# A change to a kernel

A Trainium2 kernel in Tile for eight cores. Each change is traced through the code before it is run; then its result is given, and at the end why.

## The inputs

From the reference program:

~~~python
kernel_name = 'mk_xattn_ffn_d1_seqx_r2_09bacb'
~~~

The reference program's inputs, by name, type and shape, before any split over the cores:

~~~text
x: bfloat16 [2, 2048, 512]
ctx_1024: bfloat16 [2, 128, 512]
L0_xattn_Wq: bfloat16 [512, 512]
L0_xattn_bq: bfloat16 [512]
L0_xattn_Wk: bfloat16 [512, 512]
L0_xattn_bk: bfloat16 [512]
L0_xattn_Wv: bfloat16 [512, 512]
L0_xattn_bv: bfloat16 [512]
L0_xattn_Wo: bfloat16 [512, 512]
L0_xattn_bo: bfloat16 [512]
L0_ffn_router_w: bfloat16 [16, 512]
L0_ffn_correction_bias: bfloat16 [16]
L0_ffn_gate_w: bfloat16 [16, 512, 128]
L0_ffn_up_w: bfloat16 [16, 512, 128]
L0_ffn_down_w: bfloat16 [16, 128, 512]
L0_ffn_shared_gate_w: bfloat16 [1024, 512]
L0_ffn_shared_up_w: bfloat16 [1024, 512]
L0_ffn_shared_down_w: bfloat16 [512, 1024]
~~~

## The kernel

This version passes the check below.

~~~python
import numpy as np
import ml_dtypes
import concourse.bass as bass
from concourse import mybir
from concourse.libnrt import PhysicalAddress
from concourse.replica_groups import get_dma_mask_from_physical, logical_to_physical_core_id
F32 = mybir.dt.float32
BF = mybir.dt.bfloat16
ALU = mybir.AluOpType
ACTF = mybir.ActivationFunctionType
AX = mybir.AxisListType
L = 2048
SCALE = 0.25 / 512.0
EPS = 1e-5
def input_shard_spec():
    return {
        "x": ("core_a", ("core_b", "hbm"), None),
        "ctx_1024": ("core_a", None, None),
    }
def _constants():
    n = np.arange(L)
    h = np.zeros(L)
    odd = n % 2 == 1
    h[odd] = (2.0 / L) / np.tan(np.pi * n[odd] / L)
    q = np.arange(128)
    idx = (128 * np.arange(16)[None, :, None] + q[None, None, :] - q[:, None, None]) % L
    t = -h[idx].astype(np.float32)
    hi = t.astype(ml_dtypes.bfloat16)
    lo = (t - hi.astype(np.float32)).astype(ml_dtypes.bfloat16)
    hilb = np.stack([hi, lo], 1).reshape(128, 2 * 2048)
    sel = np.zeros((2, 80, 3, 48))
    for r in range(8):
        b, qq = divmod(r, 4)
        for m in range(2):
            for c in range(5):
                g = (4 * qq - 1 + m + c) % 16
                for v, i in enumerate((g, 15 - g, (16 - g) % 16)):
                    sel[b, 10 * r + 5 * m + c, v, i] += 1
                    sel[b, 10 * r + 5 * m + c, v, [16 + i, 32 + i]] += 1 - 2 * m
    sel = sel.reshape(2 * 80, 144).astype(np.float32)
    pick = np.zeros((4, 16, 5))
    for qq in range(4):
        for a in range(5):
            pick[qq, (4 * qq - 1 + a) % 16, a] = 1
    pick = pick.reshape(64, 5).astype(ml_dtypes.bfloat16)
    return hilb, sel, pick
def kernel(tc, ins, outs):
    nc = tc.nc
    out = outs[0]
    groups = [list(range(8))]
    hilb_np, sel_np, pick_np = _constants()
    hilb_d = nc.inline_tensor(hilb_np, name="c_hilb")
    sel_d = nc.inline_tensor(sel_np, name="c_sel")
    pick_d = nc.inline_tensor(pick_np, name="c_pick")
    gsk = nc.dram_tensor("gsk", [128 * 770], F32)
    combd = nc.dram_tensor("combd", [16, 512], BF)
    pid_sp = nc.sync.partition_id()
    V, A, P, G, SP = nc.vector, nc.scalar, nc.tensor, nc.gpsimd, nc.sync
    from contextlib import ExitStack
    with ExitStack() as es:
        es.enter_context(tc.manual_schedule())
        wp = es.enter_context(tc.sbuf_pool(name="wp", bufs=1))
        ps = es.enter_context(tc.psum_pool(name="ps", bufs=1))
        natcm = tc.sbuf_pool(name="nat", bufs=1)
        nat = natcm.__enter__()
        EARLY = {"sg_n", "su_n", "sd_n", "hilb", "sk", "wk_t", "wq_t", "wv_t", "wqT", "gsb", "wo_t", "x_t", "xT",
                 "rsb", "nmb", "ahi", "alo", "khi", "klo", "k32", "ctxT", "ctx_t", "prodb", "prod", "lnb", "vocT2", "bo_b", "xcT", "s32", "v32", "vT"}
        def T(shape, dt, name, **kw):
            return (nat if name in EARLY else wp).tile(shape, dt, name=name, **kw)
        def PS(name, dt=F32, cols=512, tag="t"):
            return ps.tile([128, cols], dt, name=name, tag=tag, bufs=4)
        anti = T([128, 128], BF, "anti")
        ident = T([128, 128], BF, "ident")
        ident32 = T([128, 128], F32, "ident32")
        onehot = T([128, 10, 10], F32, "onehot")
        blk = T([16, 16, 16], F32, "blk")
        inv512b = T([128, 128], BF, "inv512b")
        ones32 = T([128, 16], F32, "ones32")
        inv512 = T([128, 1], F32, "inv512")
        epsc = T([128, 1], F32, "epsc")
        warm = T([128, 512], BF, "warm", tag="wv")
        V.memset(warm[:], 0.0)
        V.memset(epsc[:], EPS)
        V.memset(inv512b[:], 1.0 / 512)
        V.memset(inv512[:], 1.0 / 512)
        V.memset(ones32[:], 1.0)
        def pat(t, pattern, base, mult):
            G.memset(t, 0.0)
            G.affine_select(out=t, in_=t, compare_op=ALU.not_equal, fill=1.0, base=base, pattern=pattern,
                            channel_multiplier=mult)
        pat(anti[:], [[1, 128]], -127, 1)
        pat(ident[:], [[-1, 128]], 0, 1)
        pat(ident32[:], [[-1, 128]], 0, 1)
        pat(blk[:], [[-1, 16], [0, 16]], 0, 1)
        G.memset(onehot[:], 0.0)
        for c in range(10):
            G.memset(onehot[:, c, c:c + 1], 1.0)
        gsb = T([128, 768], F32, "gsb")
        G.memset(gsb[:, 0:128], 0.0)
        G.memset(gsb[:, 640:768], 0.0)
        dT = T([10, 256], F32, "dT")
        G.memset(dT[:, 128:129], 0.0)
        A.preload_act_table_set("natural_log_exp_and_others")
        ctx_t = T([128, 512], BF, "ctx_t")
        SP.dma_start(out=ctx_t[:], in_=ins["ctx_1024"][0])
        wk_t = T([128, 4, 512], BF, "wk_t", tag="re")
        SP.dma_start(out=wk_t[:], in_=ins["L0_xattn_Wk"][:, :].rearrange("(p k) n -> p k n", p=128))
        wq_t = T([128, 4, 512], BF, "wq_t")
        SP.dma_start(out=wq_t[:], in_=ins["L0_xattn_Wq"][:, :].rearrange("(p k) n -> p k n", p=128))
        bkv = T([128, 2, 4], BF, "bkv")
        A.dma_start(out=bkv[:, 0, :], in_=ins["L0_xattn_bk"][:].rearrange("(p j) -> p j", j=4))
        x_t = T([128, 4, 512], BF, "x_t")
        SP.dma_start(out=x_t[:], in_=ins["x"][0].rearrange("(i p) c -> p i c", p=128))
        A.dma_start(out=bkv[:, 1, :], in_=ins["L0_xattn_bv"][:].rearrange("(p j) -> p j", j=4))
        bo_c = T([128, 4], BF, "bo_c")
        A.dma_start(out=bo_c[:], in_=ins["L0_xattn_bo"][:].rearrange("(p k) -> p k", k=4))
        rw_n = T([16, 512], BF, "rw_n")
        A.dma_start(out=rw_n[:], in_=ins["L0_ffn_router_w"][:, :])
        wv_t = T([128, 4, 512], BF, "wv_t")
        SP.dma_start(out=wv_t[:], in_=ins["L0_xattn_Wv"][:, :].rearrange("(p k) n -> p k n", p=128))
        bo_b = T([128, 512], BF, "bo_b")
        SP.dma_start(out=bo_b[:], in_=ins["L0_xattn_bo"][:].partition_broadcast(128))
        wo_t = T([128, 4, 512], BF, "wo_t")
        SP.dma_start(out=wo_t[:], in_=ins["L0_xattn_Wo"][:, :].rearrange("(p k) n -> p k n", p=128))
        hilb = T([128, 2, 16, 128], BF, "hilb")
        sg_n = T([128, 8, 512], BF, "sg_n")
        sg_v = ins["L0_ffn_shared_gate_w"][:, :].rearrange("(j q) c -> q j c", q=128)
        SP.dma_start(out=sg_n[:], in_=sg_v)
        sel = T([80, 3, 48], F32, "sel")
        SP.dma_start(out=sel[:].rearrange("r v c -> r (v c)"), in_=sel_d[bass.ds(pid_sp // 4 * 80, 80), :])
        pick = T([16, 5], BF, "pick")
        SP.dma_start(out=pick[:], in_=pick_d[bass.ds(pid_sp % 4 * 16, 16), :])
        cb_b = T([128, 16], BF, "cb_b")
        SP.dma_start(out=cb_b[:], in_=ins["L0_ffn_correction_bias"][:].partition_broadcast(128))
        su_n = T([128, 8, 512], BF, "su_n")
        sd_n = T([128, 4, 1024], BF, "sd_n")
        su_v = ins["L0_ffn_shared_up_w"][:, :].rearrange("(j q) c -> q j c", q=128)
        hilb_v = hilb_d[:, :].rearrange("p (h d r) -> p h d r", h=2, d=16)
        SP.dma_start(out=hilb[:, 0], in_=hilb_v[:, 0])
        def rsqrt(dst, var, name, n, scale=1.0):
            ln = T([128, n], F32, name, **({"tag": "rc"} if n == 512 else {}))
            A.activation(ln[:], var, ACTF.Ln, bias=epsc[:], scale=scale)
            A.activation(dst, ln[:], ACTF.Exp, scale=-0.5)
        def cols4(w, k, j):
            return w[:, k, :].rearrange("p (q j) -> p j q", j=4)[:, j, :]
        def csplit(w, k):
            return w.rearrange("t (p k) -> t k p", k=4)[:, k, :]
        sgT = T([128, 8, 4, 128], BF, "sgT")
        suT = T([128, 8, 4, 128], BF, "suT")
        sdT = T([128, 8, 512], BF, "sdT")
        def shared_batch(n, ev, tag="acc"):
            w, h = divmod(n, 4)
            pp = PS(f"p_s{n}", BF, 1024, tag=tag)
            for jj in range(2):
                for k in range(4):
                    o = 128 * (4 * jj + k)
                    j = 2 * h + jj
                    src = sd_n[:, k, 128 * j:128 * j + 128] if w == 2 else csplit((sg_n, su_n)[w][:, j, :], k)
                    P.transpose(pp[:, o:o + 128], src, ident[:])
            def evacuate(ev):
                if w == 2:
                    ev(sdT[:, 2 * h:2 * h + 2, :], pp[:].rearrange("p (j c) -> p j c", j=2))
                else:
                    ev((sgT, suT)[w][:, 2 * h:2 * h + 2], pp[:].rearrange("p (j k c) -> p j k c", j=2, k=4))
            if ev is None:
                return evacuate
            evacuate(ev)
        pwarm = PS("p_warm", tag="acc")
        for i in range(5):
            P.matmul(pwarm[:], warm[:, 0:128], warm[:], start=True, stop=True)
        p1 = PS("p_ctx", BF, 1024)
        for k in range(4):
            P.transpose(p1[:, 128 * k:128 * k + 128], csplit(ctx_t[:], k), anti[:])
        ctxT = T([128, 4, 128], BF, "ctxT")
        V.tensor_copy(ctxT[:], p1[:, 0:512].rearrange("p (k s) -> p k s", k=4))
        for i in range(4):
            P.matmul(pwarm[:, 0:256], warm[:, 0:128], warm[:, 0:256], start=True, stop=True)
        bkv32 = T([128, 2, 4], F32, "bkv32")
        V.tensor_copy(bkv32[:, 0], bkv[:, 0])
        pk = PS("p_k")
        for j in range(4):
            for k in range(4):
                P.matmul(pk[:, 128 * j:128 * j + 128], cols4(wk_t, k, j), ctxT[:, k, :], start=k == 0, stop=k == 3)
        k32 = T([128, 4, 128], F32, "k32", tag="ra")
        V.tensor_tensor(k32[:], pk[:].rearrange("p (j s) -> p j s", j=4),
                        bkv32[:, 0, :].unsqueeze(2).to_broadcast([128, 4, 128]), ALU.add)
        khi = T([128, 4, 128], BF, "khi")
        A.copy(khi[:], k32[:])
        klo = T([128, 4, 128], BF, "klo")
        V.tensor_tensor(klo[:], k32[:], khi[:], ALU.subtract)
        wqT = T([128, 4, 4, 128], BF, "wqT")
        for h in range(2):
            pw = PS(f"p_wq{h}", BF, 1024)
            for jj in range(2):
                for k in range(4):
                    o = 128 * (4 * jj + k)
                    P.transpose(pw[:, o:o + 128], cols4(wq_t, k, 2 * h + jj), ident[:])
            (A.copy, V.tensor_copy)[h](wqT[:, 2 * h:2 * h + 2], pw[:].rearrange("p (j k c) -> p j k c", j=2, k=4))
        xT = T([128, 4, 512], BF, "xT")
        st1 = T([128, 4, 6], F32, "st1")
        mv1 = T([128, 4, 2], F32, "mv1")
        for i in range(2):
            V.bn_stats(st1[:, i, :], x_t[:, i, :])
        for h in range(2):
            px = PS(f"p_x{h}", BF, 1024, tag="acc")
            for kk in range(2):
                for i in range(4):
                    o = 512 * kk + 128 * i
                    P.transpose(px[:, o:o + 128], csplit(x_t[:, i, :], 2 * h + kk), ident[:])
            A.copy(xT[:, 2 * h:2 * h + 2, :], px[:].rearrange("p (k t) -> p k t", k=2))
        for i in range(2, 4):
            V.bn_stats(st1[:, i, :], x_t[:, i, :])
        for i in range(4):
            V.bn_aggr(mv1[:, i, :], st1[:, i, :])
        nmean = T([128, 4], BF, "nmean")
        V.tensor_scalar(nmean[:], mv1[:, :, 0], -1.0, None, ALU.mult)
        rs1 = T([128, 4], F32, "rs1")
        pa = PS("p_a")
        for k in range(4):
            for j in range(4):
                P.matmul(pa[:, 128 * k:128 * k + 128], wqT[:, j, k, :], khi[:, j, :], start=j == 0, stop=False)
                P.matmul(pa[:, 128 * k:128 * k + 128], wqT[:, j, k, :], klo[:, j, :], start=False, stop=j == 3)
        rwc = T([16, 512], F32, "rwc", tag="rd")
        rsum = T([16, 2], F32, "rsum")
        A.activation(rwc[:], rw_n[:], ACTF.Identity, accum_out=rsum[:, 0:1])
        A.mul(rsum[:, 1:2], rsum[:, 0:1], -1.0 / 512)
        ahi = T([128, 4, 128], BF, "ahi")
        pav = pa[:].rearrange("p (k s) -> p k s", k=4)
        A.copy(ahi[:], pav)
        rsqrt(rs1[:], mv1[:, :, 1], "rs1l", 4)
        alo = T([128, 4, 128], BF, "alo")
        V.tensor_tensor(alo[:], pav, ahi[:], ALU.subtract)
        rs1h = T([128, 2, 4], BF, "rs1h")
        V.tensor_copy(rs1h[:, 0], rs1[:])
        V.tensor_tensor(rs1h[:, 1], rs1[:], rs1h[:, 0], ALU.subtract)
        asum32 = T([128, 128], F32, "asum32")
        V.tensor_reduce(asum32[:], pa[:].rearrange("p (k s) -> p s k", k=4), AX.X, ALU.add)
        asum = T([128, 128], BF, "asum")
        V.tensor_copy(asum[:], asum32[:])
        pv = PS("p_v", tag="acc")
        def values(j0, j1):
            for j in range(j0, j1):
                for k in range(4):
                    P.matmul(pv[:, 128 * j:128 * j + 128], cols4(wv_t, k, j), ctxT[:, k, :], start=k == 0, stop=k == 3)
        values(0, 2)
        A.activation(rwc[:], rw_n[:], ACTF.Identity, bias=rsum[:, 1:2])
        pgs = [PS(f"p_g{v}") for v in range(2)]
        halves = [slice(256 * v, 256 * v + 256) for v in range(2)]
        for v in range(2):
            for k in range(4):
                P.matmul(pgs[v][:, 0:256], ahi[:, k, :], xT[:, k, halves[v]], start=k == 0, stop=False)
        pmb = PS("p_mb", tag="acc")
        for i in range(4):
            P.matmul(pmb[:, 128 * i:128 * i + 128], nmean[:, i:i + 1].to_broadcast([128, 128]), ident[:], start=True, stop=True)
        nmb = T([128, 512], BF, "nmb")
        A.copy(nmb[:], pmb[:])
        prs = PS("p_rs", tag="acc")
        for i in range(4):
            for h in range(2):
                P.matmul(prs[:, 128 * i:128 * i + 128], rs1h[:, h, i:i + 1].to_broadcast([128, 128]), ident[:], start=h == 0, stop=h == 1)
        rsb = T([128, 512], F32, "rsb", tag="rc")
        A.copy(rsb[:], prs[:])
        gdst = gsk[0:128 * 768].rearrange("(s f) -> s f", f=768)
        for v in range(2):
            for k in range(4):
                P.matmul(pgs[v][:, 0:256], alo[:, k, :], xT[:, k, halves[v]], start=False, stop=False)
            P.matmul(pgs[v][:, 0:256], asum[:], nmb[:, halves[v]], start=False, stop=True)
            V.tensor_tensor(gsb[:, 128 + 256 * v:384 + 256 * v], pgs[v][:, 0:256], rsb[:, halves[v]], ALU.mult)
            SP.dma_start(out=gdst[:, 384 * v:384 * v + 384], in_=gsb[:, 384 * v:384 * v + 384])
        SP.dma_start(out=hilb[:, 1], in_=hilb_v[:, 1])
        sk = T([128, 2, 640], F32, "sk")
        SP.dma_start(out=sk[:, 0, :], in_=bass.AP(gsk, 127, [[767, 128], [1, 640]]))
        SP.dma_start(out=sk[:, 1, :], in_=bass.AP(gsk, 1, [[769, 128], [1, 640]]))
        xb = T([128, 4, 512], F32, "xb")
        for i in range(4):
            G.tensor_tensor(xb[:, i, :], x_t[:, i, :], bo_b[:], ALU.add)
        xcT = T([128, 4, 512], BF, "xcT", tag="re")
        for k in range(4):
            G.tensor_tensor(xcT[:, k, :], xT[:, k, :], nmb[:], ALU.add)
        SP.dma_start(out=su_n[:, 0:4], in_=su_v[:, 0:4])
        SP.dma_start(out=su_n[:, 4:8], in_=su_v[:, 4:8])
        ga, ua, da = [], [], []
        def load_experts(q, upto):
            es_ = slice(4 * q, 4 * q + 4)
            if len(ga) <= q:
                ga.append(T([128, 4, 4, 128], BF, f"ga{q}"))
                SP.dma_start(out=ga[q][:], in_=ins["L0_ffn_gate_w"][es_].rearrange("e (p k) h -> p e k h", p=128))
                ua.append(T([128, 4, 4, 128], BF, f"ua{q}"))
                SP.dma_start(out=ua[q][:], in_=ins["L0_ffn_up_w"][es_].rearrange("e (p k) h -> p e k h", p=128))
            if upto == 3:
                da.append(T([128, 4, 512], BF, f"da{q}"))
                SP.dma_start(out=da[q][:], in_=ins["L0_ffn_down_w"][es_].rearrange("e h c -> h e c"))
        V.tensor_copy(bkv32[:, 1], bkv[:, 1])
        values(2, 4)
        rwh = T([16, 2, 512], BF, "rwh")
        A.copy(rwh[:, 0], rwc[:])
        for n in range(3):
            shared_batch(n, A.copy)
        v32 = T([128, 4, 128], F32, "v32", tag="rb")
        V.tensor_tensor(v32[:], pv[:].rearrange("p (j s) -> p j s", j=4),
                        bkv32[:, 1, :].unsqueeze(2).to_broadcast([128, 4, 128]), ALU.add)
        vT = T([128, 2, 4, 128], BF, "vT")
        V.tensor_copy(vT[:, 0], v32[:])
        V.tensor_tensor(vT[:, 1], v32[:], vT[:, 0], ALU.subtract)
        V.tensor_tensor(rwh[:, 1], rwc[:], rwh[:, 0], ALU.subtract)
        pvo = PS("p_vo", tag="acc")
        for h in range(2):
            for j in range(4):
                P.matmul(pvo[:], vT[:, h, j, :], wo_t[:, j, :], start=h == 0 and j == 0, stop=h == 1 and j == 3)
        prw = PS("p_rw", BF, 1024, tag="acc")
        for h in range(2):
            for k in range(4):
                P.transpose(prw[:, 64 * h + 16 * k:64 * h + 16 * k + 16], csplit(rwh[:, h, :], k), ident[0:16, 0:16])
        rwT = T([128, 2, 4, 16], BF, "rwT")
        A.copy(rwT[:].rearrange("p h k e -> p (h k e)"), prw[:, 0:128])
        st2 = T([128, 4, 6], F32, "st2")
        mv2 = T([128, 4, 2], F32, "mv2")
        def xb_stats(i0, i1):
            for i in range(i0, i1):
                V.bn_stats(st2[:, i, :], xb[:, i, :])
        xb_stats(0, 2)
        vst = T([128, 6], F32, "vst")
        vmv = T([128, 2], F32, "vmv")
        V.bn_stats(vst[:], pvo[:])
        V.bn_aggr(vmv[:], vst[:])
        voc = T([128, 512], BF, "voc")
        vocl = T([128, 512], BF, "vocl")
        V.tensor_scalar(voc[:], pvo[:], vmv[:, 0:1], None, ALU.subtract)
        V.scalar_tensor_tensor(vocl[:], pvo[:], vmv[:, 0:1], voc[:], ALU.subtract, ALU.subtract)
        shared_batch(3, A.copy)
        vo = T([128, 512], BF, "vo", tag="wv")
        A.copy(vo[:], pvo[:])
        xb_stats(2, 4)
        for i in range(4):
            V.bn_aggr(mv2[:, i, :], st2[:, i, :])
        plog = PS("p_log")
        plv = plog[:, 0:64].rearrange("p (i e) -> p i e", i=4)
        for h in range(2):
            for k in range(4):
                P.matmul(plv, bo_c[:, k:k + 1].to_broadcast([128, 128]),
                         rwT[:, h, k, :].unsqueeze(1).to_broadcast([128, 4, 16]), start=h == 0 and k == 0, stop=False)
        for i in range(4):
            for h in range(2):
                for k in range(4):
                    P.matmul(plog[:, 16 * i:16 * i + 16], xT[:, k, 128 * i:128 * i + 128], rwT[:, h, k, :], start=False, stop=False)
        pd = PS("p_d")
        for c in range(10):
            o = 128 * (c % 5)
            P.matmul(pd[0:10, 0:128], onehot[:, c, :], sk[:, c // 5, o:o + 128], start=c == 0, stop=c == 9)
        V.tensor_copy(dT[:, 0:128], pd[0:10, 0:128])
        V.tensor_copy(dT[:, 129:256], pd[0:10, 127:0:-1])
        pvt = PS("p_vt", BF, 1024, tag="acc")
        for h in range(2):
            for k in range(4):
                P.transpose(pvt[:, 512 * h + 128 * k:512 * h + 128 * k + 128], csplit((voc, vocl)[h][:], k), ident[:])
        vocT2 = T([128, 2, 4, 128], BF, "vocT2")
        A.mul(vocT2[:, 0].rearrange("p k s -> p (k s)"), pvt[:, 0:512], 2.0)
        V.tensor_scalar(vocT2[:, 1].rearrange("p k s -> p (k s)"), pvt[:, 512:1024], 2.0, None, ALU.mult)
        shared_batch(4, A.copy)
        shared_batch(5, A.copy)
        hl = [(h, g, k) for (h, g) in ((0, 0), (0, 1), (1, 0)) for k in range(4)]
        def value_products():
            pq = PS("p_q", tag="acc")
            pgq = PS("p_gq")
            for n, (h, g, k) in enumerate(hl):
                P.matmul(pq[:, 0:128], vocT2[:, h, k, :], vocT2[:, g, k, :], start=n == 0, stop=n == 11)
            for h in range(2):
                for k in range(4):
                    P.matmul(pq[:, 128:129], vocT2[:, h, k, :], bo_c[:, k:k + 1], start=h == 0 and k == 0, stop=h == 1 and k == 3)
            for n, (h, g, k) in enumerate(hl):
                P.matmul(pq[:, 144:160], vocT2[:, h, k, :], rwT[:, g, k, :], start=n == 0, stop=n == 11)
            for k in range(4):
                P.matmul(pgq[:], vocT2[:, 0, k, :], xT[:, k, :], start=k == 0, stop=False)
            return pq, pgq
        def value_tail(pq):
            qh = T([128, 2, 128], BF, "qh")
            V.tensor_scalar(qh[:, 0], pq[:, 0:128], 0.25, None, ALU.mult)
            V.scalar_tensor_tensor(qh[:, 1], pq[:, 0:128], 0.25, qh[:, 0], ALU.mult, ALU.subtract)
            vbo2 = T([128, 1], F32, "vbo2")
            V.tensor_copy(vbo2[:], pq[:, 128:129])
            vorw = T([128, 2, 16], BF, "vorw")
            V.tensor_scalar(vorw[:, 0], pq[:, 144:160], 0.5, None, ALU.mult)
            V.scalar_tensor_tensor(vorw[:, 1], pq[:, 144:160], 0.5, vorw[:, 0], ALU.mult, ALU.subtract)
            return qh, vbo2, vorw
        dall = T([80, 256], F32, "dall")
        with tc.collective(replica_groups=groups, shared_outs=[dall[:]], sems=1) as cc:
            (recv,) = cc.sems
            inc = cc.remote_dma_broadcast_einops(dall[:], dT[:], remote_sem=recv, repeat="R p c -> S (R p) c")
            cc.wait_inc(recv, inc, acquire=[dall[:]])
        bst = T([128, 6], F32, "bst")
        bmv = T([128, 2], F32, "bmv")
        V.bn_stats(bst[:], bo_b[:])
        V.bn_aggr(bmv[:], bst[:])
        mv2h = T([128, 2, 4], BF, "mv2h")
        V.tensor_copy(mv2h[:, 0], mv2[:, :, 1])
        V.tensor_tensor(mv2h[:, 1], mv2[:, :, 1], mv2h[:, 0], ALU.subtract)
        boc = T([128, 4], F32, "boc")
        V.tensor_scalar(boc[:], bo_c[:], bmv[:, 0:1], None, ALU.subtract)
        gate = T([1, 4], F32, "gate")
        SP.dma_start(out=gate[:], in_=dall[0:1, 0:4])
        SP.dma_start(out=sd_n[:], in_=ins["L0_ffn_shared_down_w"][:, :].rearrange("(m p) h -> p m h", p=128))
        load_experts(0, 2)
        def keep_warm(n):
            pw_ = PS("p_keep", tag="acc")
            for _ in range(n):
                P.matmul(pw_[:], ident[:], xcT[:, 0, :], start=True, stop=True)
        zf = T([128, 2, 32], BF, "zf")
        pz, py = PS("p_z"), PS("p_y")
        for (t, o, c0, c1) in ((pz, 0, 16, 48), (py, 32, 0, 16)):
            for n, (v, lo, wd) in enumerate(((0, 0, 128), (2, 0, 1), (1, 128, 128))):
                P.matmul(t[0:wd, o:o + c1 - c0], dall[:, lo:lo + wd], sel[:, v, c0:c1], start=n == 0, stop=n == 2 and t is pz)
        V.tensor_copy(zf[:, 0], pz[:, 0:32])
        V.tensor_tensor(zf[:, 1], pz[:, 0:32], zf[:, 0], ALU.subtract)
        keep_warm(1)
        for d in range(16):
            P.matmul(py[:, 32:48], hilb[:, 1, d, :], zf[:, 0, 16 - d:32 - d], start=False, stop=False)
        for d in range(16):
            P.matmul(py[:, 0:32].rearrange("p (h i) -> p h i", h=2), hilb[:, 0, d, :], zf[:, :, 16 - d:32 - d], start=False, stop=d == 15)
        keep_warm(1)
        corr = T([128, 16], F32, "corr")
        V.tensor_reduce(corr[:], py[:, 0:48].rearrange("p (h i) -> p i h", h=3), AX.X, ALU.add)
        pc = PS("p_c")
        pyv = pc[0:16, 0:128]
        P.transpose(pyv, corr[:], ident32[:])
        cT = T([16, 128], F32, "cT")
        NEG = -3.0e38
        cand = T([16, 16], F32, "cand")
        tmp1 = T([16, 128], F32, "tmp1")
        V.max(cand[:, 0:8], pyv)
        V.match_replace(tmp1[:], cand[:, 0:8], pyv, NEG)
        V.max(cand[:, 8:16], tmp1[:])
        cb = T([16, 16, 16], F32, "cb")
        V.tensor_tensor(cb[:], cand[:].unsqueeze(1).to_broadcast([16, 16, 16]), blk[:], ALU.mult)
        shared_batch(6, A.copy)
        A.copy(cT[:], pyv)
        shared_batch(7, V.tensor_copy)
        keep_warm(1)
        pt = PS("p_t")
        P.matmul(pt[0:16, 0:256], ones32[0:16, 0:16], cb[:].rearrange("p a b -> p (a b)"), start=True, stop=True)
        v16 = T([16, 16], F32, "v16")
        tmp2 = T([16, 256], F32, "tmp2")
        nmx = T([16, 1], F32, "nmx")
        e15 = T([16, 15], F32, "e15")
        den = T([16, 1], F32, "den")
        eall = T([16, 128], F32, "eall")
        rden = T([16, 1], F32, "rden")
        wsel = T([16, 128], F32, "wsel")
        wbf = T([16, 2, 128], BF, "wbf")
        pq, pgq = value_products()
        V.max(v16[:, 0:8], pt[0:16, 0:256])
        V.match_replace(tmp2[:], v16[:, 0:8], pt[0:16, 0:256], NEG)
        V.tensor_scalar(nmx[:], v16[:, 0:1], -SCALE, None, ALU.mult)
        V.max(v16[:, 8:16], tmp2[:])
        A.activation(eall[:], cT[:], ACTF.Exp, bias=nmx[:], scale=SCALE)
        A.activation(e15[:], v16[:, 0:15], ACTF.Exp, bias=nmx[:], scale=SCALE, accum_out=den[:])
        V.scalar_tensor_tensor(wsel[:], cT[:], v16[:, 14:15], eall[:], ALU.is_ge, ALU.mult)
        V.reciprocal(rden[:], den[:])
        V.tensor_scalar(wbf[:, 0], wsel[:], rden[:], None, ALU.mult)
        V.scalar_tensor_tensor(wbf[:, 1], wsel[:], rden[:], wbf[:, 0], ALU.mult, ALU.subtract)
        w1 = T([1, 2, 640], BF, "w1")
        for h in range(2):
            pwa, pwb = PS(f"p_wa{h}", tag="t" if h == 0 else "acc"), PS(f"p_wb{h}", tag="t" if h == 0 else "acc")
            for a in range(5):
                dst = pwa[0:1, 128 * a:128 * a + 128] if a < 3 else pwb[0:1, 128 * a - 384:128 * a - 256]
                P.matmul(dst, pick[:, a:a + 1], wbf[:, h], start=True, stop=True)
            V.tensor_copy(w1[:, h, 0:384], pwa[0:1, 0:384])
            A.copy(w1[:, h, 384:640], pwb[0:1, 0:256])
        sTf = T([128, 2, 512], BF, "sTf")
        sT, sTl = sTf[:, 0], sTf[:, 1]
        w1a = w1[:]
        for h in range(2):
            (SP, A)[h].dma_start(out=sTf[:, h], in_=bass.AP(w1a.tensor, w1a.offset + 640 * h + 1, [[w1a.ap[0][0], 1], [1, 128], [1, 512]]))
        qh, vbo2, vorw = value_tail(pq)
        load_experts(0, 3)
        for q in range(1, 4):
            load_experts(q, 3)
        for k in range(4):
            P.matmul(pgq[:], vocT2[:, 1, k, :], xT[:, k, :], start=False, stop=False)
        pe2 = PS("p_e2")
        for i in range(4):
            for h in range(2):
                P.matmul(pe2[:, 128 * i:128 * i + 128], mv2h[:, h, i:i + 1].to_broadcast([128, 128]), ident[:], start=i == 0 and h == 0, stop=False)
        shared_batch(8, A.copy)
        shared_batch(9, V.tensor_copy)
        P.matmul(pgq[:], qh[:, 0, :], sT, start=False, stop=False)
        P.matmul(pgq[:], qh[:, 1, :], sT, start=False, stop=False)
        px1 = [None] * 4
        def x1_mm(k):
            px1[k] = PS(f"p_x1{k}", tag="acc")
            P.matmul(px1[k][:], ident[:], xcT[:, k, :], start=True, stop=False)
            P.matmul(px1[k][:], csplit(voc[:], k), sT, start=False, stop=True)
        x1_mm(3)
        P.matmul(pgq[:], qh[:, 0, :], sTl, start=False, stop=True)
        prodb = T([128, 512], BF, "prodb")
        prod = T([128, 512], F32, "prod", tag="rb")
        s32 = T([128, 512], F32, "s32", tag="ra")
        x1f = T([128, 512], F32, "x1f", tag="rd")
        V.scalar_tensor_tensor(prodb[:], pgq[:], vbo2[:], sT, ALU.add, ALU.mult)
        G.tensor_tensor(s32[:], sT, sTl, ALU.add)
        A.activation(x1f[:], px1[3][:], ACTF.Identity, bias=boc[:, 3:4])
        transpose10 = shared_batch(10, None, "t")
        P.matmul(pe2[:], inv512b[:], prodb[:], start=False, stop=True)
        transpose11 = shared_batch(11, None, "t")
        for k in range(3):
            x1_mm(k)
        rstdb = T([128, 512], F32, "rstdb")
        rsqrt(rstdb[:], pe2[:], "lnb", 512)
        transpose11(A.copy)
        A.preload_act_table_set("silu_and_others")
        V.scalar_tensor_tensor(prod[:], pgq[:], vbo2[:], s32[:], ALU.add, ALU.mult)
        prodh = T([128, 2, 512], BF, "prodh")
        V.tensor_copy(prodh[:, 0], prod[:])
        transpose10(V.tensor_copy)
        xhT = T([128, 4, 512], BF, "xhT")
        G.tensor_tensor(xhT[:, 3, :], x1f[:], rstdb[:], ALU.mult)
        for k in range(3):
            V.scalar_tensor_tensor(xhT[:, k, :], px1[k][:], boc[:, k:k + 1], rstdb[:], ALU.add, ALU.mult)
        G.tensor_tensor(prodh[:, 1], prod[:], prodh[:, 0], ALU.subtract)
        vcol = T([128, 4], F32, "vcol")
        rs2 = T([128, 4], F32, "rs2")
        mhalf = T([128, 4], F32, "mhalf")
        G.memset(mhalf[:], -0.5)
        def token_scale():
            for i in range(4):
                for n, (a, h) in enumerate(((sT, 0), (sT, 1), (sTl, 0))):
                    P.matmul(plog[:, 16 * i:16 * i + 16], a[:, 128 * i:128 * i + 128], vorw[:, h, :], start=False, stop=False)
            for i in range(4):
                for h in range(2):
                    P.matmul(plog[:, 64 + i:65 + i], prodh[:, h, 128 * i:128 * i + 128], inv512b[:, 0:1], start=False, stop=i == 3 and h == 1)
            V.tensor_tensor(vcol[:], plog[:, 64:68], mv2[:, :, 1], ALU.add)
            V.tensor_scalar(vcol[:], vcol[:], EPS, None, ALU.add)
            G.tensor_tensor(rs2[:], vcol[:], mhalf[:], ALU.pow)
        route = []
        def R(eng, fn, *a, **kw):
            route.append(lambda: getattr(eng, fn)(*a, **kw))
        lg = T([128, 4, 16], F32, "lg")
        th = T([128, 4, 16], F32, "th")
        sc = T([128, 4, 16], F32, "sc")
        R(V, "tensor_tensor", lg[:], plv, rs2[:].unsqueeze(2).to_broadcast([128, 4, 16]), ALU.mult)
        R(A, "activation", th[:], lg[:], ACTF.Tanh, scale=0.5)
        R(V, "tensor_scalar", sc[:], th[:], 0.5, 0.5, ALU.mult, ALU.add)
        cb32 = T([128, 16], F32, "cb32")
        R(V, "tensor_copy", cb32[:], cb_b[:])
        sb = T([128, 4, 16], F32, "sb")
        R(V, "tensor_tensor", sb[:], sc[:], cb32[:].unsqueeze(1).to_broadcast([128, 4, 16]), ALU.add)
        def second(src, n, name):
            v = src.rearrange("p n (a b) -> p n a b", a=2)
            mx = T([128, n, 2], F32, name + "mx")
            mn = T([128, n, 2], F32, name + "mn")
            R(V, "tensor_tensor", mx[:], v[:, :, :, 0], v[:, :, :, 1], ALU.max)
            R(V, "tensor_tensor", mn[:], v[:, :, :, 0], v[:, :, :, 1], ALU.min)
            t1 = T([128, n], F32, name + "t1")
            a = T([128, n], F32, name + "a")
            b = T([128, n], F32, name + "b")
            R(V, "tensor_tensor", t1[:], mx[:, :, 0], mx[:, :, 1], ALU.max)
            R(V, "tensor_tensor", a[:], mx[:, :, 0], mx[:, :, 1], ALU.min)
            R(V, "tensor_tensor", b[:], mn[:, :, 0], mn[:, :, 1], ALU.max)
            R(V, "tensor_tensor", a[:], a[:], b[:], ALU.max)
            return t1, a
        t1, t2 = second(sb[:].rearrange("p i (g e) -> p (i g) e", g=4), 16, "ra")
        gs = T([128, 16], F32, "gs")
        R(V, "tensor_tensor", gs[:], t1[:], t2[:], ALU.add)
        _, g2 = second(gs[:].rearrange("p (i g) -> p i g", g=4), 4, "rb")
        gm = T([128, 4, 4], F32, "gm")
        R(V, "tensor_tensor", gm[:], gs[:].rearrange("p (i g) -> p i g", g=4), g2[:].unsqueeze(2).to_broadcast([128, 4, 4]), ALU.is_ge)
        R(V, "tensor_scalar", gm[:], gm[:], -1.0, 1.0e30, ALU.add, ALU.mult)
        msk = T([128, 4, 16], F32, "msk")
        R(V, "tensor_tensor", msk[:].rearrange("p i (g e) -> p (i g) e", g=4), sb[:].rearrange("p i (g e) -> p (i g) e", g=4),
          gm[:].rearrange("p i g -> p (i g)").unsqueeze(2).to_broadcast([128, 16, 4]), ALU.add)
        m8 = T([128, 4, 8], F32, "m8")
        for i in range(4):
            R(V, "max", m8[:, i, :], msk[:, i, :])
        wv = T([128, 4, 16], F32, "wv")
        R(V, "tensor_tensor", wv[:], msk[:], m8[:, :, 3:4].to_broadcast([128, 4, 16]), ALU.is_ge)
        R(V, "tensor_tensor", wv[:], wv[:], sc[:], ALU.mult)
        ws = T([128, 4], F32, "ws")
        R(V, "tensor_reduce", ws[:], wv[:], AX.X, ALU.add)
        R(V, "tensor_scalar", ws[:], ws[:], 1e-20, None, ALU.add)
        R(V, "reciprocal", ws[:], ws[:])
        comb = T([128, 4, 16], F32, "comb")
        R(V, "tensor_tensor", comb[:], wv[:], ws[:].unsqueeze(2).to_broadcast([128, 4, 16]), ALU.mult)
        cmT = T([16, 512], BF, "cmT")
        state = {}
        def comb_out():
            pcm = PS("p_cm")
            for i in range(4):
                P.transpose(pcm[0:16, 128 * i:128 * i + 128], comb[:, i, :], ident32[:])
            A.copy(cmT[:], pcm[0:16, :])
            SP.dma_start(out=combd[:, :], in_=cmT[:])
            for q in range(2):
                SP.dma_start(out=cbb[:, 8 * q:8 * q + 8, :], in_=combd[8 * q:8 * q + 8, :].partition_broadcast(128))
        natcm.__exit__(None, None, None)
        lp = es.enter_context(tc.sbuf_pool(name="lp", bufs=1, reuse_waits="tile"))
        hp = es.enter_context(tc.sbuf_pool(name="hp", bufs=3, reuse_waits="tile"))
        cbb = lp.tile([128, 16, 512], BF, name="cbb")
        SPLIT = 12
        GROUPS = ((0, 256), (256, 384), (384, 512))
        work = [(n, 0, 512) for n in range(SPLIT)]
        for (a, b) in GROUPS:
            work += [(n, a, b) for n in range(SPLIT, 24)]
        PIECES = [(0, 256, 0, 512), (256, 384, 0, 512), (384, 512, 0, 256), (384, 512, 256, 512)]
        landed = [lp.tile([128, 7, (b - a) // 128, c1 - c0], BF, name=f"landed{a}_{c0}") for (a, b, c0, c1) in PIECES]
        def memsets():
            for t in landed:
                G.memset(t[:].rearrange("p r i c -> p (r i c)"), 0.0)
        acc = [PS(f"acc{i}", tag="acc") for i in range(4)]
        def weights(n):
            if n < 8:
                return sgT[:, n], suT[:, n], sdT[:, n, :]
            e = n - 8
            return ga[e // 4][:, e % 4], ua[e // 4][:, e % 4], da[e // 4][:, e % 4, :]
        def gate_up(idx):
            n, a, b = work[idx]
            w = b - a
            gw, uw, _ = weights(n)
            if w == 512:
                pgt, put = PS(f"pg{idx}"), PS(f"pu{idx}")
                pgt, put = pgt[:], put[:]
            else:
                pgu = PS(f"pgu{idx}")
                pgt, put = pgu[:, 0:w], pgu[:, 256:256 + w]
            order = [(pgt, gw, k) for k in range(4)] + [(put, uw, k) for k in range(4)]
            if idx == 0:
                order = [(t, m, k) for k in (0, 1, 3, 2) for (t, m) in ((pgt, gw), (put, uw))]
            for (t, m, k) in order:
                P.matmul(t, m[:, k, :], xhT[:, k, a:b], start=k == 0, stop=k == (2 if idx == 0 else 3))
            sl = hp.tile([128, 512], F32, name="sl")
            A.activation(sl[:, 0:w], pgt, ACTF.Silu)
            if a == 384:
                hh = hp.tile([128, 128], BF, name="hq", bufs=24 - SPLIT)
            else:
                hh = hp.tile([128, 512], BF, name="hh", bufs=4)
            if n < 8:
                V.tensor_tensor(hh[:, 0:w], put, sl[:, 0:w], ALU.mult)
            else:
                h0 = hp.tile([128, 512], BF, name="h0")
                V.tensor_tensor(h0[:, 0:w], put, sl[:, 0:w], ALU.mult)
                V.tensor_tensor(hh[:, 0:w], h0[:, 0:w], cbb[:, n - 8, a:b], ALU.mult)
            return hh
        of = out[:, :, :].rearrange("b (q i p) c -> p (b q) i c", i=4, p=128)
        def down(idx, hh):
            n, a, b = work[idx]
            dw = weights(n)[2]
            if a == 384:
                late.append((hh, dw))
                P.matmul(accl[0][:, 0:256], hh[:, 0:128], dw[:, 0:256], start=n == SPLIT, stop=n == 23)
                if n == 23:
                    send(2, [accl[0][:, 0:256]])
                    for m, (h, d) in enumerate(late):
                        P.matmul(accl[1][:, 0:256], h[:, 0:128], d[:, 256:512], start=m == 0, stop=m == len(late) - 1)
                    send(3, [accl[1][:, 0:256]])
                return
            for i in range(a // 128, b // 128):
                P.matmul(acc[i][:], hh[:, 128 * i - a:128 * i - a + 128], dw, start=n == 0, stop=n == 23 or (i == 3 and n == SPLIT - 1))
            if n == SPLIT - 1:
                V.tensor_tensor(xb[:, 3, :], acc[3][:], xb[:, 3, :], ALU.add)
                accl.append(PS("accl0", tag="acc"))
            if n == 23:
                send(0 if a == 0 else 1, [acc[i][:] for i in range(a // 128, b // 128)])
                if a == 256:
                    accl.append(PS("accl1", tag="acc"))
        late, accl = [], []
        def send(g, src):
            a, b, c0, c1 = PIECES[g]
            lo, hi, dst = a // 128, b // 128, landed[g]
            og = lp.tile([128, hi - lo, c1 - c0], BF, name=f"og{g}")
            for i in range(lo, hi):
                V.tensor_tensor(og[:, i - lo, :], src[i - lo], xb[:, i, c0:c1], ALU.add)
            for arm in tc.SwitchCoreId([mybir.EngineType.Pool], n=128):
                rank = arm.logical % 8
                phys = [logical_to_physical_core_id(arm.logical - rank + r, arm.node_id_4) % 128 for r in range(8)]
                masks = [get_dma_mask_from_physical(phys[r], phys[0]) for r in range(8)]
                home = PhysicalAddress.from_phys(phys[0], node_id=arm.node_id_4)
                if rank == 0:
                    cc.wait_entry_barrier(synchronizes=[dst[:]])
                    cc.wait_inc(cc.sems[g], sum(bin(m).count("1") for m in masks[1:]), acquire=[dst[:]])
                else:
                    cc.remote_dma(dst[:, rank - 1].rearrange("p i c -> p (i c)"), og[:].rearrange("p i c -> p (i c)"),
                                  remote_sem=cc.sems[g], pid=home.pnc, routing_id=home.rid, dma_engine_mask=masks[rank])
            for i in range(lo, hi):
                SP.dma_start(out=of[:, 0, i, c0:c1], in_=og[:, i - lo, :])
            for i in range(lo, hi):
                SP.dma_start(out=of[:, 1:8, i, c0:c1], in_=dst[:, :, i - lo, :])
        pending = [(0, gate_up(0))]
        token_scale()
        memsets()
        cc = es.enter_context(tc.collective(replica_groups=groups, shared_outs=[t[:] for t in landed], sems=len(landed)))
        ri = 0
        for idx in range(1, len(work)):
            for f in route[ri:ri + 10] if idx > 1 else ():
                f()
                ri += 1
            if idx == 2:
                for i in range(4):
                    P.matmul(acc[i][:], sT[:, 128 * i:128 * i + 128], vo[:], start=False, stop=False)
            if idx == 6:
                comb_out()
            pending.append((idx, gate_up(idx)))
            lag = 1 if work[idx][2] - work[idx][1] == 512 else 2
            while len(pending) > lag:
                down(*pending.pop(0))
        for one in pending:
            down(*one)
~~~

## The check

Each version is built for the chip and then run in the instruction-level simulator with its race detector on. The run must end, and the outputs must be finite and agree with the reference within bounds. A version can fail by a data race, a semaphore race, a deadlock, NaN or inf, wrong values, a read of memory that it has not written, or a refusal by the build. The simulator fills memory that was never written with NaN and refuses most reads of bytes that still belong to an earlier tile. Tile gives a tile its slot at its first write; tiles of one tag take their slots in the order in which the code first writes them, while other ready work may be reordered; a deadlock over slots is found when the kernel is built.

## Change 1, to the kernel above

~~~diff
--- before.py
+++ after.py
@@ -580,12 +580,22 @@
         comb = T([128, 4, 16], F32, "comb")
         R(V, "tensor_tensor", comb[:], wv[:], ws[:].unsqueeze(2).to_broadcast([128, 4, 16]), ALU.mult)
         cmT = T([16, 512], BF, "cmT")
+        cnt = T([1, 5, 16], F32, "cnt")
+        zrow = T([1, 128], BF, "zrow")
+        V.memset(zrow[:], 0.0)
+        used = T([1, 5, 16], mybir.dt.int32, "used")
         state = {}
         def comb_out():
-            pcm = PS("p_cm")
+            pcm, pcn = PS("p_cm"), PS("p_cn")
+            P.matmul(pcn[0:1, 0:64], ones32[:, 0:1], comb[:].rearrange("p i e -> p (i e)"), start=True, stop=True)
             for i in range(4):
                 P.transpose(pcm[0:16, 128 * i:128 * i + 128], comb[:, i, :], ident32[:])
             A.copy(cmT[:], pcm[0:16, :])
+            V.tensor_copy(cnt[:, 1:5], pcn[0:1, 0:64].rearrange("p (i e) -> p i e", i=4))
+            V.tensor_tensor(cnt[:, 1], cnt[:, 1], cnt[:, 2], ALU.add)
+            V.tensor_tensor(cnt[:, 0], cnt[:, 3], cnt[:, 4], ALU.add)
+            V.tensor_tensor(cnt[:, 0], cnt[:, 0], cnt[:, 1], ALU.add)
+            V.tensor_scalar(used[:], cnt[:], 0.0, None, ALU.is_gt)
             SP.dma_start(out=combd[:, :], in_=cmT[:])
             for q in range(2):
                 SP.dma_start(out=cbb[:, 8 * q:8 * q + 8, :], in_=combd[8 * q:8 * q + 8, :].partition_broadcast(128))
@@ -593,11 +603,14 @@
         lp = es.enter_context(tc.sbuf_pool(name="lp", bufs=1, reuse_waits="tile"))
         hp = es.enter_context(tc.sbuf_pool(name="hp", bufs=3, reuse_waits="tile"))
         cbb = lp.tile([128, 16, 512], BF, name="cbb")
-        SPLIT = 12
+        FIRST = list(range(7)) + [8 + e for e in range(5)]
+        REST = [8 + e for e in range(5, 16)] + [7]
         GROUPS = ((0, 256), (256, 384), (384, 512))
-        work = [(n, 0, 512) for n in range(SPLIT)]
+        ROWS = {(0, 512): 0, (0, 256): 1, (256, 384): 3, (384, 512): 4}
+        flags = {}
+        work = [(n, 0, 512) for n in FIRST]
         for (a, b) in GROUPS:
-            work += [(n, a, b) for n in range(SPLIT, 24)]
+            work += [(n, a, b) for n in REST]
         PIECES = [(0, 256, 0, 512), (256, 384, 0, 512), (384, 512, 0, 256), (384, 512, 256, 512)]
         landed = [lp.tile([128, 7, (b - a) // 128, c1 - c0], BF, name=f"landed{a}_{c0}") for (a, b, c0, c1) in PIECES]
         def memsets():
@@ -622,12 +635,24 @@
             order = [(pgt, gw, k) for k in range(4)] + [(put, uw, k) for k in range(4)]
             if idx == 0:
                 order = [(t, m, k) for k in (0, 1, 3, 2) for (t, m) in ((pgt, gw), (put, uw))]
-            for (t, m, k) in order:
-                P.matmul(t, m[:, k, :], xhT[:, k, a:b], start=k == 0, stop=k == (2 if idx == 0 else 3))
+            def products():
+                for (t, m, k) in order:
+                    P.matmul(t, m[:, k, :], xhT[:, k, a:b], start=k == 0, stop=k == (2 if idx == 0 else 3))
+            if n < 8:
+                products()
+            else:
+                flags[idx] = nc.values_load(used[0:1, ROWS[a, b], n - 8:n - 7], engines=[mybir.EngineType.PE], min_val=0, max_val=1,
+                                            skip_runtime_bounds_check_because="a comparison result, 0 or 1")
+                for arm in tc.Switch({mybir.EngineType.PE: flags[idx]}, n=2):
+                    if arm == 1:
+                        products()
+                    else:
+                        for t in (pgt, put):
+                            P.matmul(t, inv512b[0:1, :], xhT[0:1, 0, a:b], start=True, stop=True)
             sl = hp.tile([128, 512], F32, name="sl")
             A.activation(sl[:, 0:w], pgt, ACTF.Silu)
             if a == 384:
-                hh = hp.tile([128, 128], BF, name="hq", bufs=24 - SPLIT)
+                hh = hp.tile([128, 128], BF, name="hq", bufs=len(REST))
             else:
                 hh = hp.tile([128, 512], BF, name="hh", bufs=4)
             if n < 8:
@@ -639,27 +664,46 @@
             return hh
         of = out[:, :, :].rearrange("b (q i p) c -> p (b q) i c", i=4, p=128)
         def down(idx, hh):
+            if work[idx][0] < 8:
+                return contribute(idx, hh)
+            for arm in tc.Switch({mybir.EngineType.PE: flags[idx]}, n=2):
+                if arm == 1:
+                    contribute(idx, hh)
+        def contribute(idx, hh):
             n, a, b = work[idx]
             dw = weights(n)[2]
             if a == 384:
-                late.append((hh, dw))
-                P.matmul(accl[0][:, 0:256], hh[:, 0:128], dw[:, 0:256], start=n == SPLIT, stop=n == 23)
-                if n == 23:
-                    send(2, [accl[0][:, 0:256]])
-                    for m, (h, d) in enumerate(late):
-                        P.matmul(accl[1][:, 0:256], h[:, 0:128], d[:, 256:512], start=m == 0, stop=m == len(late) - 1)
-                    send(3, [accl[1][:, 0:256]])
-                return
-            for i in range(a // 128, b // 128):
-                P.matmul(acc[i][:], hh[:, 128 * i - a:128 * i - a + 128], dw, start=n == 0, stop=n == 23 or (i == 3 and n == SPLIT - 1))
-            if n == SPLIT - 1:
+                P.matmul(accl[0][:, 0:256], hh[:, 0:128], dw[:, 0:256], start=False, stop=n == REST[-1])
+            else:
+                for i in range(a // 128, b // 128):
+                    P.matmul(acc[i][:], hh[:, 128 * i - a:128 * i - a + 128], dw, start=n == 0,
+                             stop=n == REST[-1])
+        late, accl = [], []
+        def finish(idx, hh):
+            n, a, b = work[idx]
+            if a == 384:
+                late.append((idx, hh))
+            if idx == len(FIRST) - 1:
+                P.matmul(acc[3][:], sT[:, 384:512], vo[:], start=False, stop=True)
                 V.tensor_tensor(xb[:, 3, :], acc[3][:], xb[:, 3, :], ALU.add)
                 accl.append(PS("accl0", tag="acc"))
-            if n == 23:
+                P.matmul(accl[0][:, 0:256], zrow[:], xhT[0:1, 0, 0:256], start=True, stop=False)
+            if n == REST[-1] and a < 384:
                 send(0 if a == 0 else 1, [acc[i][:] for i in range(a // 128, b // 128)])
                 if a == 256:
                     accl.append(PS("accl1", tag="acc"))
-        late, accl = [], []
+                    P.matmul(accl[1][:, 0:256], zrow[:], xhT[0:1, 0, 0:256], start=True, stop=False)
+            if n == REST[-1] and a == 384:
+                send(2, [accl[0][:, 0:256]])
+                for (i, h) in late:
+                    dw = weights(work[i][0])[2]
+                    if i not in flags:
+                        P.matmul(accl[1][:, 0:256], h[:, 0:128], dw[:, 256:512], start=False, stop=True)
+                        continue
+                    for arm in tc.Switch({mybir.EngineType.PE: flags[i]}, n=2):
+                        if arm == 1:
+                            P.matmul(accl[1][:, 0:256], h[:, 0:128], dw[:, 256:512], start=False, stop=False)
+                send(3, [accl[1][:, 0:256]])
         def send(g, src):
             a, b, c0, c1 = PIECES[g]
             lo, hi, dst = a // 128, b // 128, landed[g]
@@ -687,17 +731,20 @@
         cc = es.enter_context(tc.collective(replica_groups=groups, shared_outs=[t[:] for t in landed], sems=len(landed)))
         ri = 0
         for idx in range(1, len(work)):
-            for f in route[ri:ri + 10] if idx > 1 else ():
+            for f in route[ri:ri + 15] if idx > 1 else ():
                 f()
                 ri += 1
             if idx == 2:
-                for i in range(4):
+                for i in range(3):
                     P.matmul(acc[i][:], sT[:, 128 * i:128 * i + 128], vo[:], start=False, stop=False)
-            if idx == 6:
+            if idx == 5:
                 comb_out()
             pending.append((idx, gate_up(idx)))
             lag = 1 if work[idx][2] - work[idx][1] == 512 else 2
             while len(pending) > lag:
-                down(*pending.pop(0))
+                one = pending.pop(0)
+                down(*one)
+                finish(*one)
         for one in pending:
             down(*one)
+            finish(*one)
~~~

### Trace

**1. Hunks in order.**
- New `wp` tiles `cnt` [1,5,16] F32, `zrow` [1,128] BF and `used` [1,5,16] int32. `comb_out` gains the PSUM tile `pcn` (tag `t`), one PE matmul, one VectorE copy, three adds and a compare.
- `SPLIT` becomes `FIRST` = 0..6, 8..12 and `REST` = 13..23, 7. `ROWS` and `flags` are new.
- `gate_up`: for n ≥ 8 a register is loaded on PE and a `tc.Switch` picks the real products or two one-row matmuls. The `hq` depth becomes `len(REST)`.
- `down`/`contribute`/`finish`: expert contributions are conditional; `accl[0]` and `accl[1]` are opened with a zero matmul; the `sT`·`vo` product for `acc[3]` moves into `finish`.
- Main loop: 15 route entries a trip, the `vo` product over `range(3)`, `comb_out` at idx 5.

**2. Counts and flags.** `comb` is [128, i, e], so `ones32[:, 0:1]` against 64 columns gives a [1,64] row of per-tile sums. Rows 1..4 of `cnt` receive the four token tiles. Row 1 then becomes tiles 0+1, row 0 becomes 2+3, and row 0 finally becomes all four. Rows 3 and 4 stay single tiles. `ROWS` asks for 0, 1, 3, 4, which are whole, 0:256, 256:384 and 384:512. The indices agree. Every element of `cnt` is written before `used` reads it. The weights are a sigmoid times a 0/1 mask, so a zero sum means a zero contribution. `used` is computed in SBUF by VectorE, and `pcn` is the only PSUM input of its copy. Legal and right.

**3. Is `comb` complete when `comb_out` is issued?** Route entries: 5 up to `sb`, 6 in the first `second`, `gs` makes 12, the second `second` 18, `gm` 20, `msk` 21, the `m8` loop 25, `wv` twice 27, `ws` three 30, `comb` 31. At 15 a trip, idx 2 issues 1–15, idx 3 issues 16–30, idx 4 issues 31. `comb_out` at idx 5 follows. The first expert is `FIRST[7]` = 8 at idx 7, so `used` and `cbb` are written earlier in code order.

**4. PSUM accumulators.** `acc[i]` starts at n = 0, unconditional. The last of `REST` is 7, a shared block, also unconditional, so each of `acc[0..2]` gets its stop. `accl[0]` begins with `zrow[:]` (K = 1, M = 128) against `xhT[0:1, 0, 0:256]`, start=True: it writes zeros over 128 partitions × 256 columns and sets the bits there, so a skipped arm leaves a valid sum and a taken arm adds. The PSUM page of the Trainium skill describes exactly that add-where-set rule. `accl[1]` gets the same. Nothing is left unwritten.

**5. Skipped arm in `gate_up`.** Both `pgt` and `put` get a start=True matmul. At w < 512 they share one bank, and the second start clears the first's bits, not its data; nothing accumulates afterwards. `A.activation` then reads finite numbers. No NaN arises.

**6. Who holds `vo`, and until when?** `vo = T([128, 512], BF, "vo", tag="wv")`. Tag `wv` in pool `wp` has bufs=1. `warm` carries the same tag. The routing tile is `wv = T([128, 4, 16], F32, "wv")` with no tag; `T` passes `name=name`, and a tile without a tag takes its name as tag. So `warm`, `vo` and `wv` go in turn through one slot. Neither `vo` nor `wv` is in `EARLY`, so both are in `wp`.

Before the change the last read of `vo` was the idx 2 loop over four accumulators. The first write of `wv` is route entry 26, the `is_ge`. At ten a trip that was idx 4, after the last read of `vo` in code order.

**7. Same places after the change.** At idx 2 the loop is `for i in range(3)`. The fourth read is in `finish`:
`P.matmul(acc[3][:], sT[:, 384:512], vo[:], start=False, stop=True)` under `idx == len(FIRST) - 1`, that is idx 11.

When is `finish(11)` called? Trip 12 appends idx 12 with w = 256, so lag is 2 and `pending` holds 11 and 12: no pop. Trip 13 holds three and pops 11. So `vo` is read after `gate_up(13)`.

The first write of `wv`, entry 26, is now issued in trip 3. It needs the slot of `vo`, free only after all readers of `vo`, the one from trip 13 included.

**8. Can PE reach that read while `wv` waits?** PE takes its work in program order. Before trip 13 it has in `comb_out` (trip 5) the matmul over `comb[:]` and the four transposes of `comb`. `comb` is entry 31, computed from `wv` and `ws`. PE also needs `used` at trip 7 for the register that `tc.Switch` branches on, and `used` comes from `comb`. The cycle is therefore:
- VectorE's first write of `wv` waits for the release of `vo`;
- the release waits for PE's `acc[3]` matmul in `finish(11)`;
- that matmul stands behind PE's matmul on `comb`;
- `comb` waits for `wv`.

Can the `vo` matmul be moved ahead? The kernel is under `tc.manual_schedule()`, and the read also follows branches on `flags[7]`..`flags[11]`, which need `used`. It closes a group whose earlier members need `hh` from `cbb`, itself from `comb`. No reordering opens the loop. The data do not matter either: the route runs on every core.

**9. Remaining places.** `hq` depth is 12, and `REST` has 12 members held in `late`: it fits. `pcm` and `pcn` take two tag `t` slots at trip 5; `plog` was last read by route entry 1, and the `pg`/`pu` pair of trip 4 drains through ScalarE and VectorE, so four slots suffice. The three new tiles add under 1 KiB. Up to eleven register values stay live for `late`; the Trainium skill does not say how many PE has, and no verdict rests on it.

**10. Weighing.** The flag arithmetic, the skipped arms and the zero openings hold up. The moved read of `vo` does not: it outlives the first write of the next tile in its one-slot tag, and PE cannot get there without that tile's result. This is certain on every schedule, and a slot cycle is met when the kernel is built, before any value is computed. A refusal of the read as stale would need the slot to be handed over early, but the slot goes over only after all accessors. Forecast: deadlock over tag `wv`, between `vo` and `wv`.

Verdict before the run: it deadlocks (chance of passing: 4 in 100).

### Result

The version deadlocked.

~~~text
concourse.bass_interp.DeadlockException: Deadlock detected!
Tile wv_916 (needed by I-1047, InstTensorTensor from kernel.py::535) is waiting for a slot of tag 'wv' (without tag= or offset=, a tile's tag is its name) of pool 'wp' (bufs=1); all of that tag's slots are held by vo_496.
If the tiles on a line above must be live at the same time, raise bufs= for their tag or give some of them another tag.
Core 0, ins I-1048, InstTensorTensor from kernel.py::535 deadlocked waiting for instruction I-1047, InstTensorTensor from kernel.py::535 to complete in instruction I-1048
Core 0, ins I-1049, InstTensorReduce from kernel.py::535 deadlocked waiting for instruction I-1048, InstTensorTensor from kernel.py::535 to complete in instruction I-1049
Core 0, ins I-1065, InstTensorTensor from kernel.py::659 deadlocked waiting for instruction I-1051, InstReciprocal from kernel.py::535 to start in instruction I-1065
Core 0, ins I-1070, InstTensorTensor from kernel.py::535 deadlocked waiting for instruction I-1065, InstTensorTensor from kernel.py::659 to start in instruction I-1070
Core 0, ins I-1084, InstTensorTensor from kernel.py::659 deadlocked waiting for instruction I-1070, InstTensorTensor from kernel.py::535 to start in instruction I-1084
Core 0, ins I-1084, InstTensorTensor from concourse/k
~~~

## Trying a fix

Steps 6 to 8 found this: `wv_916` (I-1047, route entry 26) waits for tag `wv`'s only slot, held by `vo_496`. The repair must return the `acc[3]` read of `vo` to trip 2 and leave an unconditional closing matmul; `zrow` supplies it without more SBUF.

~~~diff
--- before.py
+++ after.py
@@ -685,5 +685,5 @@
                 late.append((idx, hh))
             if idx == len(FIRST) - 1:
-                P.matmul(acc[3][:], sT[:, 384:512], vo[:], start=False, stop=True)
+                P.matmul(acc[3][:], zrow[:], xhT[0:1, 0, :], start=False, stop=True)
                 V.tensor_tensor(xb[:, 3, :], acc[3][:], xb[:, 3, :], ALU.add)
                 accl.append(PS("accl0", tag="acc"))
@@ -736,5 +736,5 @@
                 ri += 1
             if idx == 2:
-                for i in range(3):
+                for i in range(4):
                     P.matmul(acc[i][:], sT[:, 128 * i:128 * i + 128], vo[:], start=False, stop=False)
             if idx == 5:
~~~

All four reads of `vo` now stand in trip 2, ahead of route entry 26 in trip 3, so the slot passes on without any result of `comb`. The closing matmul adds zero over all 512 columns whether the expert arms ran or not. No tile is added. The remaining risk is what the deadlock hid: PE registers for the saved flags, and ordering across the many branches. Chance of passing: 72 in 100.

The patched version passed the check.

The run confirms that the patched kernel builds without the slot cycle and passes. It does not show which arms ran, and the patched version was not run on a chip. The patch cures the fault and gives up the moved `vo` product, adding one zero matmul. In the text before the patch, "The repair must return the `acc[3]` read of `vo` to trip 2" is too strong: the message also offers to "raise bufs=" or to give some of the tiles "another tag".

## Why change 1 failed

The rule that decides the case comes from the code and the message: a tile without a tag takes its name as tag, so two tiles that look unrelated can share a slot, and the later one waits for every reader of the earlier one.

In the passing kernel the four reads of `vo` were issued at idx 2, and the routing tile was first written at idx 4. PE needed no routing result before those reads, so the single slot was enough.

On a chip. The build stops while the instructions are being ordered, so no program exists and nothing reaches a chip.

The trace in hindsight. The forecast was right, with the real cause. Steps 6 to 8 decided it, and they hold.

Recounted: 31 route entries, with `wv` first written by entry 26. At 15 a trip that is trip 3; at ten a trip it was idx 4. Idx 11 is popped in trip 13. `REST` has 12 members, 11 of them experts.

Step 9 left the number of PE register values open. The patched version keeps the same flags, branches and tag `t` tiles and passed, so neither the registers nor those slots stop this kernel. Its passing also agrees with steps 2 to 5 in the simulator, except that the `acc[3]` group now ends with a zero matmul. The run shown does not say whether any flag was 0, so it does not show that the skipped arms were taken.

To carry over. When a change moves the last read of a tile later, find every tile of the same tag, counting names that act as tags, and check that no later tile in that slot feeds work which must be done before the moved read, whether the read needs its result or the reading engine has to pass it first.
